# A change to a kernel

A Trainium2 kernel in raw Bass. Each change is traced through the code before it is run; then its result is given, and at the end why.

## The inputs

From the reference program:

~~~python
kernel_name = 'mk_adj_resnorm_d4_adj_r2_8c1f83'
~~~

The reference program's inputs, by name, type and shape:

~~~text
x: float32 [8, 1024, 128]
adj: float32 [8, 1024, 1024]
L0_gnn_Wq: float32 [128, 128]
L0_gnn_bq: float32 [128]
L0_gnn_Wk: float32 [128, 128]
L0_gnn_Wv: float32 [128, 128]
L0_gnn_bv: float32 [128]
L1_gnn_W: float32 [128, 128]
L1_gnn_b: float32 [128]
L2_gnn_W: float32 [128, 128]
L2_gnn_a: float32 [4, 64]
L3_gnn_B: float32 [128, 128]
~~~

## The kernel

This version passes the check below. Parts that the changes do not touch are left out, as marked.

~~~python
from contextlib import ExitStack
import concourse.bass as bass
from concourse import mybir
F32 = mybir.dt.float32
F16 = mybir.dt.float16
BF16 = mybir.dt.bfloat16
ALU = mybir.AluOpType
ACT = mybir.ActivationFunctionType
AX_X = mybir.AxisListType.X
RMAX = bass.bass_isa.ReduceOp.max
P = 128
EPS = 1e-5
NEG = 10000.0
STEEP = 1e20
# ... lines 15 to 19 left out
class Graph:
    def __init__(self, base, turn=None):
        self.base, self.turn = base, turn
        self.parity = base % 2
    def before(self, n=1):
        return Graph(self.base - n, self.turn)
    def count(self, per, k=0):
        n = self.base * per + k
        return n if self.turn is None else self.turn * (2 * per) + n
# ... lines 29 to 31 left out
def gnn_kernel(nc, x, adj, Wq, bq, Wk, WvT, bv, W1T, b1, W2, a2, B3, out):
    NB, N, D = x.shape
    T = N // P
    H = a2.shape[0]
    DH = D // H
    SCALE = float(D) ** -0.5
    VW = 2 * DH + 2
    HW = DH + 1
    assert D == P and T == 8 and NB % 2 == 0
    x_v = x.rearrange("b (t p) d -> b p t d", p=P)
    adj_v = adj.rearrange("b (t p) m -> b p t m", p=P)
# ... lines 43 to 64 stand in the diff
    OLDER = ("x2T", "wh", "sj", "mask", "c", "out3")
    ctx = ExitStack()
    with ctx:
        def sb(name, shape, dt):
            return ctx.enter_context(nc.sbuf_tensor(name, shape, dt))
        def sem(name):
            return ctx.enter_context(nc.semaphore(name))
        adjs = [sb(f"adj{p}", [P, T, N], F16) for p in range(2)]
        adjTs = [sb(f"adjT{p}", [P, T, N], F16) for p in range(2)]
# ... lines 74 to 84 left out
        x0 = sb("x0", [P, T, D], F32)
        x1 = sb("x1", [P, T, D], F32)
        x2 = sb("x2", [P, T, D], F32)
        x3 = sb("x3", [P, T, D], F32)
        parts1 = sb("parts1", [P, 3, T, D], BF16)
        xT = sb("xT", [P, N], F32)
        qT = sb("qT", [P, N], F32)
        x2T = sb("x2T", [P, N], F32)
        agg1T, agg3T = qT, x2T
        vparts = sb("vparts", [P, T, H, 3, VW], BF16)
        flat = vparts[:, :, :, :, :].rearrange("p t h s c -> p (t h s c)")
        qb, xb = flat[:, 0:N], flat[:, N:2 * N]
        parts3 = flat[:, 0:3 * N].rearrange("p (s t d) -> p s t d", s=3, d=D)
        vv = sb("vv", [P, T, D + 1], F32)
        wh = sb("wh", [P, T, D + 2 * H], F32)
        sjrow = sb("sjrow", [P, 2, N], F32)
        steps = sb("steps", [P, STEPS, N], BF16)
# ... lines 102 to 113 left out
        wqk = sb("wqk", [P, D], F32)
        wv_s = sb("wv_s", [P, D], F32)
        w1_s = sb("w1_s", [P, D], F32)
        b3_s = sb("b3_s", [P, D], F32)
# ... lines 118 to 120 left out
        bqcol = sb("bqcol", [P, 2], F32)
# ... lines 122 to 125 left out
        dcol = [sb(f"dcol{p}", [P, T], F32) for p in range(2)]
# ... lines 127 to 136 left out
        minussi = sb("minussi", [P, T, H], F32)
        stats = sb("stats", [P, T, 6], F32)
# ... lines 139 to 144 stand in the diff
        wv_in = sem("wv_in")
        bv_in = sem("bv_in")
        heads_in = sem("heads_in")
        late_in = sem("late_in")
        x_in = sem("x_in")
# ... lines 150 to 156 left out
        full = {n: sem(f"{n}_full") for n in
                ("xT", "q", "v", "at", "s", "st", "agg1", "out1", "x2T", "wh", "sj", "mask", "c", "agg3", "out3")}
        read = {n: sem(f"{n}_read") for n in full if n != "out3"}
# ... lines 160 to 173 left out
        y_made = [sem(f"y_made{n}") for n in range(4)]
        stats_made = [sem(f"stats_made{n}") for n in range(4)]
# ... lines 176 to 181 stand in the diff
        z1_made = sem("z1_made")
        mloc_made = sem("mloc_made")
# ... lines 184 to 187 left out
        vals_made = sem("vals_made")
        high_made = sem("high_made")
        rest_made = sem("rest_made")
        middle_made = sem("middle_made")
        low_made = sem("low_made")
# ... lines 193 to 200 left out
        def slot(kind, name, k):
            return ring[(ORDER[kind].index((name, k)) + SHIFT[kind]) % SLOTS]
# ... lines 203 to 206 left out
        def whole(slot_):
            return slot_[:, :, :].rearrange("p b c -> p (b c)")
        def by_tile(slot_):
            return whole(slot_).rearrange("p (t c) -> p t c", c=P)
# ... lines 211 to 220 left out
        def _(sp):
# ... lines 222 to 249 left out
            def store(g):
                for k in range(2):
                    ts = slice(4 * k, 4 * k + 4)
# ... lines 253 to 271 left out
        def _(pool):
            def load_adj(g):
                n = g.base if g.turn is None else g.turn * 2 + g.base
                for k in range(2):
                    ts = slice(4 * k, 4 * k + 4)
# ... lines 277 to 280 left out
            pool.affine_select(out=identf[:, :], in_=identf[:, :], compare_op=ALU.not_equal, fill=1.0,
                               base=0, pattern=[[-1, P]], channel_multiplier=1).then_inc(ident_made, 1)
# ... lines 283 to 285 left out
            pool.memset(vv[:, :, D:D + 1], 1.0).then_inc(pool_init, 1)
            pool.wait_ge(pool_init, 3)
            pool.wait_ge(bv_in, 16)
            def bias_x0(g):
                pool.wait_ge(full["xT"], g.count(1, 1))
                pool.tensor_tensor(x0[:, :, :], x0[:, :, :], bv_s[:, :].unsqueeze(1).broadcast_to([P, T, D]),
                                   ALU.add).then_inc(x0_biased, 1)
            def degree_of(g):
# ... lines 294 to 298 left out
                pool.tensor_tensor(dcol[g.parity][:, :], degree[:, :], powers[:, :, 0], ALU.pow).then_inc(degrees, 1)
            def rstd_of(layer, g, halves=range(2)):
                for k in halves:
                    ts = slice(4 * k, 4 * k + 4)
                    pool.wait_ge(meanvar_made[layer], g.count(2, k + 1))
                    pool.nop(nofuse=True)
                    pool.tensor_scalar(vareps[:, layer, ts], meanvar[:, layer, ts, 1], EPS, None, ALU.add)\
                        .then_inc(vareps_made[layer], 1)
# ... lines 307 to 312 stand in the diff
                pool.partition_all_reduce(mall[:, :], mloc[:, :], P, RMAX).then_inc(mall_made, 1)
            def values_of(kind, o, n):
                vals, hs = VALS[kind], PIECES[kind][n]
                if n == 0:
                    pool.wait_ge(ex_made, o.count(1, 1))
                    pool.nop(nofuse=True)
                    for m in range(2):
                        pool.tensor_copy(vals[:, :, :, m * HW + DH], ex[:, m, :, :]).then_inc(vals_made, 1)
                heads = wh[:, :, 0:D].rearrange("p t (h d) -> p t h d", h=H)
                for m in range(2):
                    at = m * HW
                    pool.tensor_tensor(vals[:, :, hs, at:at + DH], heads[:, :, hs, :],
                                       ex[:, m, :, hs].unsqueeze(3).broadcast_to([P, T, hs.stop - hs.start, DH]),
                                       ALU.mult).then_inc(vals_made, 1)
# ... lines 327 to 333 stand in the diff
                pieces = len(PIECES[kind])
                for n in range(pieces + 2):
# ... lines 336 to 341 left out
            def combine_heads(o):
                for h in range(H - 1):
                    pool.wait_ge(read["c"], o.count(2 * H, 2 * h + 2))
                    if h == 0:
                        pool.wait_ge(read["mask"], o.count(2, 2))
# ... lines 347 to 353 left out
                    pool.tensor_tensor(num2[:, :, :], cs[:, :, 0:HW], f[0], ALU.mult).then_inc(num_made, 1)
                    pool.wait_ge(num_made, o.count(4 * (H - 1), 4 * h + 1))
                    pool.tensor_tensor(num[:, :, :], num[:, :, :], f[1], ALU.mult).then_inc(num_made, 1)
                    pool.wait_ge(num_made, o.count(4 * (H - 1), 4 * h + 3))
                    pool.tensor_tensor(num[:, :, :], num[:, :, :], num2[:, :, :], ALU.add).then_inc(num_made, 1)
            def add_diagonal(g):
                pool.wait_ge(full["agg1"], g.count(2, 2))
                for t in range(T):
                    d = adjTs[g.parity][:, t, t * P:(t + 1) * P]
                    ins = pool.tensor_tensor(d, d, ident16[:, :], ALU.add)
                ins.then_inc(diag_added, 1)
            def step(kind, g):
                o = g.before()
# ... lines 367 to 375 stand in the diff
                if kind != "first":
                    combine_heads(o)
                    rstd_of(2, o)
                    if o.turn is not None or o.base < NB - 2:
# ... lines 380 to 388 left out
        def _(act):
            act.wait_ge(wqk_full, 1)
            act.activation(wqk[:, :], Z[:, 0, 0:D], ACT.Copy)
            act.activation(bqcol[:, 1:2], Z[:, 1, 0:1], ACT.Copy, scale=SCALE).then_inc(act_init, 1)
            act.wait_ge(act_init, 1)
            def sum_rows(g):
# ... lines 395 to 397 left out
                for t in range(T):
                    if t >= STEPS:
                        act.wait_ge(rowsums, g.count(T, t - STEPS + 1))
                    act.activation(steps[:, t % STEPS, :], adjs[g.parity][:, t, :], ACT.Copy,
                                   accum_out=rowacc[:, t:t + 1]).then_inc(rowsums, 1)
# ... lines 403 to 420 stand in the diff
                    act.activation(dst[:, c * 512:(c + 1) * 512], Z[:, c, :], ACT.Copy).then_inc(read[name], 1)
# ... lines 422 to 428 stand in the diff
                elif name == "wh":
                    take(kind, o, name, k, wh[:, 4 * k:4 * k + 4, :], quarters(src)[:, :, 0:D + 2 * H])\
                        .then_inc(read[name], 1)
                elif name == "sj":
                    take(kind, o, name, k, sjT, whole(src)[0:H, :]).then_inc(read[name], 1)
            def factors(o):
                act.wait_ge(exin_made, o.count(5, 5))
                act.activation(ex[:, :, :, :], exin[:, :, :, :], ACT.Exp).then_inc(ex_made, 1)
            def step_tile(kind, o, n):
                h, t = STEP_TILES[kind][n]
                if n >= STEPS:
                    was_h, was_t = STEP_TILES[kind][n - STEPS]
                    act.wait_ge(c_made, o.count(H * T, was_h * T + was_t + 1))
                if t == 0:
                    act.wait_ge(sj_in[h % 2], o.count(32, 16 * (h // 2) + 16))
                act.activation(steps[:, n % STEPS, :], sjrow[:, h % 2, :], ACT.Relu, bias=steepsi[:, t, h:h + 1],
                               scale=STEEP).then_inc(step_made, 1)
            def exp_tile(kind, g, n):
                act.wait_ge(full["st"], g.count(T, n + 1))
                if g.turn is not None or g.base > 0 or n >= 2:
                    act.wait_ge(probs_used, g.count(T, n - 1))
# ... lines 450 to 473 stand in the diff
                    take_sums("agg1", g, agg1T)
                if kind != "first":
                    take_sums("agg3", o, agg3T)
            program(act, step)
        @block.vector
        def _(dve):
            dve.wait_ge(ident_made, 2)
            dve.tensor_copy(ident16[:, :], identf[:, :]).then_inc(dve_init, 1)
            def project_heads():
                dve.wait_ge(heads_in, 32)
                heads = wext[:, 0:D].rearrange("p (h d) -> p h d", h=H)
                for n in range(2):
                    dve.tensor_tensor(rest[:, n * D:(n + 1) * D].rearrange("p (h d) -> p h d", h=H), heads,
                                      abc[:, :, n, :], ALU.mult).then_inc(dve_init, 1)
# ... lines 488 to 493 left out
            def make_maskb(g):
                if g.turn is not None or g.base > 0:
                    dve.wait_ge(full["st"], g.count(T))
                if g.turn is not None or g.base > 1:
                    dve.wait_ge(full["c"], g.before().count(2 * H, -2))
                for t in range(T):
                    if t % 4 == 0:
# ... lines 501 to 516 stand in the diff
                            .then_inc(guarded, 1)
            def row_maximum(kind, g, t):
                s = whole(slot(kind, "s", t))
# ... lines 520 to 522 left out
                dve.tensor_tensor_reduce(out=s, in0=s, in1=maskb[:, t, :], scale=1.0, scalar=LOWEST,
                                         op0=ALU.add, op1=ALU.max, accum_out=smax[:, t:t + 1]).then_inc(read["s"], 1)
            def guard_heads(o):
# ... lines 526 to 528 left out
                dve.wait_ge(read["wh"], o.count(2, 2))
                dve.tensor_reduce(mloc[:, :], si.rearrange("p t h -> p h t"), AX_X, ALU.max).then_inc(mloc_made, 1)
                dve.tensor_scalar(steepsi[:, :, :], si, STEEP, None, ALU.mult)
                dve.tensor_scalar(minussi[:, :, :], si, -1.0, None, ALU.mult).then_inc(minussi_made, 1)
                dve.wait_ge(mall_made, o.count(1, 1))
                dve.tensor_tensor(exin[:, 0, :, :], si, m, ALU.subtract).then_inc(exin_made, 1)
                dve.tensor_tensor(wsj[:, :, :], sj, m, ALU.add).then_inc(exin_made, 1)
                dve.wait_ge(exin_made, o.count(5, 1))
                dve.tensor_scalar(exin[:, 1, :, :], exin[:, 0, :, :], SLOPE2, None, ALU.mult).then_inc(exin_made, 1)
                dve.wait_ge(exin_made, o.count(5, 2))
                dve.tensor_scalar(exin[:, 2, :, :], wsj[:, :, :], 0.0, 1.0 - SLOPE2, ALU.min, ALU.mult)\
                    .then_inc(exin_made, 1)
                dve.tensor_scalar(exin[:, 3, :, :], wsj[:, :, :], 0.0, SLOPE2 - 1.0, ALU.max, ALU.mult)\
                    .then_inc(exin_made, 1)
# ... lines 543 to 558 stand in the diff
                        dve.wait_ge(full["c"], o.count(2 * H, 2))
                for t in tiles:
                    if (h, t) in STEP_TILES[kind]:
                        n = STEP_TILES[kind].index((h, t))
# ... lines 563 to 565 left out
                    else:
# ... lines 567 to 569 left out
                        dve.scalar_tensor_tensor(c_of[:, t, :], sjrow[:, h % 2, :], minussi[:, t, h:h + 1],
                                                 adjs[o.parity][:, t, :], ALU.is_ge, ALU.mult).then_inc(c_made, 1)
            def context(g, k):
                zq = quarters(Z)
                dve.wait_ge(probs_used, g.count(T, 4 * k + 4))
                dve.reciprocal(rden[:, 4 * k:4 * k + 4], zq[:, :, D]).then_inc(rden_made, 1)
                dve.wait_ge(rden_made, g.count(2, k + 1))
                if k == 0:
                    dve.wait_ge(x0_biased, g.count(1, 1))
                for j in range(4):
                    t = 4 * k + j
                    ins = dve.scalar_tensor_tensor(x1[:, t, :], zq[:, j, 0:D], rden[:, t:t + 1], x0[:, t, :],
                                                   ALU.mult, ALU.add)
                ins.then_inc(y_made[0], 1)
            def norm_stats(layer, g, xn, k):
                dve.wait_ge(y_made[layer], g.count(2, k + 1))
                for t in range(4 * k, 4 * k + 4):
                    ins = dve.bn_stats(stats[:, t, :], xn[:, t, :])
                ins.then_inc(stats_made[layer], 1)
                dve.wait_ge(stats_made[layer], g.count(2, k + 1))
                dve.nop(nofuse=True)
                for t in range(4 * k, 4 * k + 4):
                    ins = dve.bn_aggr(meanvar[:, layer, t, :], stats[:, t, :])
                ins.then_inc(meanvar_made[layer], 1)
            def norm_apply(layer, g, xn, k):
                dve.wait_ge(rstd_made[layer], g.count(2, k + 1))
                for t in range(4 * k, 4 * k + 4):
                    ins = dve.tensor_scalar(xn[:, t, :], xn[:, t, :], meanvar[:, layer, t, 0:1], rstd[:, layer, t:t + 1],
                                            ALU.subtract, ALU.mult)
                ins.then_inc(normed[layer], 1)
            def split_half(parts, k, src, done, g, per, at):
                left = rest[:, :].rearrange("p (t d) -> p t d", d=D)
                ts = slice(4 * k, 4 * k + 4)
                dve.tensor_copy(parts[:, 0, ts, :], src).then_inc(done, 1)
                dve.wait_ge(done, g.count(per, at + 1))
                dve.tensor_tensor(left, src, parts[:, 0, ts, :], ALU.subtract).then_inc(done, 1)
                dve.wait_ge(done, g.count(per, at + 2))
                dve.tensor_copy(parts[:, 1, ts, :], left).then_inc(done, 1)
                dve.wait_ge(done, g.count(per, at + 3))
                dve.tensor_tensor(parts[:, 2, ts, :], left, parts[:, 1, ts, :], ALU.subtract).then_inc(done, 1)
            def split_x1(g, k):
                dve.wait_ge(normed[0], g.count(2, k + 1))
# ... lines 612 to 621 stand in the diff
            def sums_of_masks(kind, o, k):
                dve.wait_ge(full["mask"], o.count(2, k + 1))
                if k == 0 and kind != "last":
                    dve.wait_ge(probs_used, o.count(T, 2 * T))
                dve.tensor_copy(msum[:, 4 * k:4 * k + 4, :], quarters(slot(kind, "mask", k))[:, :, 0:H * HW])\
                    .then_inc(read["mask"], 1)
            def sums_of_head(kind, o, h, k):
# ... lines 629 to 632 left out
                src = quarters(slot(kind, "c", n))[:, :, 0:3 * VW].rearrange("p t (s c) -> p t c s", s=3)
                dve.tensor_reduce(csum[:, h % 2, 4 * k:4 * k + 4, :], src, AX_X, ALU.add).then_inc(read["c"], 1)
            def combine_last_head(o, k):
                h, ts = H - 1, slice(4 * k, 4 * k + 4)
                dve.wait_ge(read["c"], o.count(2 * H, 2 * h + k + 1))
                if k == 0:
                    dve.wait_ge(read["mask"], o.count(2, 2))
# ... lines 640 to 649 left out
            def head_out(o, h, ts=slice(0, T)):
                cols, tiles = slice(h * DH, (h + 1) * DH), ts.stop - ts.start
# ... lines 652 to 658 left out
                dve.tensor_tensor(gatout[:, ts, :], num[:, ts, 0:DH], rgat[:, ts].unsqueeze(2).broadcast_to([P, tiles, DH]),
                                  ALU.mult).then_inc(gat_made, 1)
# ... lines 661 to 663 left out
                ins = dve.tensor_tensor(x3[:, ts, cols], gatout[:, ts, :], x2[:, ts, cols], ALU.add)
                if h == H - 1:
                    ins.then_inc(y_made[2], 1)
            def layer1_out(kind, g, k):
                s = by_tile(slot(kind, "out1", k))
                half = x2[:, 4 * k:4 * k + 4, :]
                dve.wait_ge(full["out1"], g.count(2, k + 1))
# ... lines 671 to 674 left out
                for j in range(4):
                    t = 4 * k + j
                    ins = dve.scalar_tensor_tensor(x2[:, t, :], s[:, j, :], rrow[:, t:t + 1], b1_s[:, :], ALU.mult, ALU.add)
                ins.then_inc(read["out1"], 1)
                dve.wait_ge(read["out1"], g.count(2, k + 1))
                dve.scalar_tensor_tensor(half, half, SLOPE1, half, ALU.mult, ALU.max).then_inc(z1_made, 1)
                dve.wait_ge(z1_made, g.count(2, k + 1))
                dve.tensor_tensor(half, half, x1[:, 4 * k:4 * k + 4, :], ALU.add).then_inc(y_made[1], 1)
# ... lines 683 to 688 stand in the diff
                                                   ALU.mult, ALU.add)
                ins.then_inc(y_made[3], 1)
            def finish_layer3(g):
                norm_stats(3, g, x3, 0)
                norm_stats(3, g, x3, 1)
                norm_apply(3, g, x3, 0)
                norm_apply(3, g, x3, 1)
# ... lines 696 to 721 left out
            def last_heads(kind, o):
                head_out(o, 0)
                for h in (2, 3):
                    sums_of_head(kind, o, h, 0)
                    if h == 3:
                        head_out(o, 2)
                        combine_last_head(o, 0)
                        head_out(o, 3, slice(0, 4))
                        norm_stats(2, o, x3, 0)
                    sums_of_head(kind, o, h, 1)
                    if h == 2:
                        head_out(o, 1)
# ... lines 734 to 742 stand in the diff
                    guard_heads(o)
                    layer2_of_last(o)
# ... lines 745 to 749 left out
                    norm_apply(3, o, x3, 1)
                    return
                dve.wait_ge(read["xT"], g.count(1, 1))
                dve.tensor_copy(xb, xT[:, :]).then_inc(xb_made, 1)
# ... lines 754 to 776 stand in the diff
                if kind == "full":
                    sums_of_masks(kind, o, 0)
                    mins(kind, o, 2)
# ... lines 780 to 805 left out
        def _(pe):
# ... lines 807 to 813 left out
            def claim(kind, g, name, k):
                n = ORDER[kind].index((name, k))
                if n >= SLOTS:
                    (was, j), of = ORDER[kind][n - SLOTS], g
                elif kind == "first":
                    return slot(kind, name, k)
                elif g.turn is None and g.base == 1:
                    (was, j), of = ORDER["first"][n - SLOTS], g.before()
                else:
                    (was, j), of = ORDER["full"][n - SLOTS], g.before()
                if was in OLDER:
                    of = of.before()
                if was == "out3":
                    pe.wait_ge(y_made[3], of.count(2, j + 1))
                else:
                    pe.wait_ge(read[was], of.count(PER[was], j + 1))
                return slot(kind, name, k)
            def transposes(kind, g, h, name, src):
                s = whole(claim(kind, h, name, 0))
# ... lines 833 to 858 stand in the diff
                    for half in adj_in[g.parity]:
                        pe.wait_ge(half, g.count_own(16, 16))
                for t in range(T):
                    last = pe.matmul(s[:, t, :], adjs[g.parity][:, t, m * P:(m + 1) * P], ident16[:, :],
                                     start=True, stop=True)
                last.then_inc(full["at"], 1)
            def guard_scores(kind, g, t):
                s = claim(kind, g, "s", t)
                if t == 0:
                    pe.wait_ge(xb_made, g.count(1, 1))
                    pe.wait_ge(qb_made, g.count(1, 1))
                for c in range(2):
                    last = pe.matmul(s[:, c, :], qb[:, t * P:(t + 1) * P], xb[:, c * 512:(c + 1) * 512],
                                     start=True, stop=True)
                last.then_inc(full["s"], 1)
            def head_inputs(kind, g, name, k):
                o = g.before()
                if name == "x2T":
                    pe.wait_ge(normed[1], o.count(2, 2))
# ... lines 878 to 892 left out
            def scores(kind, g, n):
                c = n // 4
                s = claim(kind, g, "st", n)
                for j in range(2):
                    kt = 2 * (n % 4) + j
                    if n % 4 == 0 and j == 0:
                        pe.wait_ge(guarded, g.count(T, 4 * c + 4))
                    for q in range(4):
                        pe.matmul(s[:, j, q * P:(q + 1) * P], maskb[:, 4 * c + q, kt * P:(kt + 1) * P],
                                  ident16[:, :], start=q == 0, stop=False, skip_group_check=True)
                    last = pe.matmul(s[:, j, :], xT[:, kt * P:(kt + 1) * P], qT[:, c * 512:(c + 1) * 512],
                                     start=False, stop=True, skip_group_check=True)
                last.then_inc(full["st"], 1)
            def context(g, n):
                c = n // 4
                zq = quarters(Z)
                if n == 0:
                    pe.wait_ge(read["v"], g.count(1, 1))
                    if g.turn is not None or g.base > 1:
                        pe.wait_ge(read["agg3"], g.before(2).count(2, 2))
                    if g.turn is not None or g.base > 0:
                        pe.wait_ge(read["agg1"], g.count(1))
                elif n == 4:
                    pe.wait_ge(y_made[0], g.count(2, 1))
                pe.wait_ge(read["st"], g.count(T, n + 1))
                for j in range(2):
                    kt = 2 * (n % 4) + j
                    for q in range(4):
                        last = pe.matmul(zq[:, q, 0:D + 1], probs[:, n % 2, j, q * P:(q + 1) * P], vv[:, kt, :],
                                         start=kt == 0 and q % 2 == 0, stop=kt == T - 1, skip_group_check=True)
                last.then_inc(probs_used, 1)
            def mask_sums(kind, g, k):
# ... lines 925 to 931 stand in the diff
                        for part in range(3):
                            last = pe.matmul(s[:, j, 0:H * HW], adjs[o.parity][:, t, jt * P:(jt + 1) * P],
# ... lines 934 to 936 left out
            def head_sums(kind, g, n):
# ... lines 938 to 940 left out
                s = quarters(claim(kind, g, "c", n))
                for j in range(4):
                    jt = 4 * (n % 2) + j
# ... lines 944 to 955 stand in the diff
                            pe.wait_ge(*second_half)
# ... lines 957 to 966 stand in the diff
                for j in range(4):
                    t = 4 * k + j
                    last = pe.matmul(s[:, j, :], aggT[:, t * P:(t + 1) * P], weights[:, :], start=True, stop=True)
                last.then_inc(full[out], 1)
            def layer1(kind, g):
                pe.wait_ge(split1, g.count(8, 4))
# ... lines 973 to 1004 stand in the diff
                        if name == "mask":
                            mask_sums(kind, g, k)
                        elif name == "c":
                            head_sums(kind, g, k)
# ... lines 1009 to 1017 stand in the diff
    import numpy as _np
# ... lines 1019 to 1040 left out
~~~

## The check

Each version is built for the chip and then run in the instruction-level simulator with its race detector on. The run must end, and the outputs must be finite and agree with the reference within bounds. A version can fail by a data race, a semaphore race, a deadlock, NaN or inf, wrong values, a read of memory that it has not written, or a refusal by the build. The simulator fills memory that was never written with NaN and refuses most reads of bytes that still belong to an earlier tile.

## Change 1, to the kernel above

~~~diff
--- before.py
+++ after.py
@@ -43,22 +43,27 @@
     out_v = out.rearrange("b (t p) d -> b p t d", p=P)
     sj_dram = nc.dram_tensor("sj_rows", (H, N), F32).ap()
     at, s_groups = [("at", m) for m in range(T)], [("s", t) for t in range(T)]
-    project_groups = [("xT", 0), at[0], at[1], ("q", 0), at[2], at[3], ("v", 0)]
     heads_up = [("x2T", 0), ("wh", 0), ("wh", 1), ("sj", 0)]
     heads_last = [("x2T", 0), ("sj", 0), ("wh", 0), ("wh", 1)]
-    mixed = [at[4], s_groups[0], at[5], s_groups[1], at[6], heads_up[0], s_groups[2], at[7], heads_up[1],
-             s_groups[3], heads_up[2], s_groups[4], heads_up[3]] + s_groups[5:]
+    opening = [("xT", 0), at[0], at[1], ("q", 0), at[2], ("v", 0), heads_up[0], s_groups[0], at[3],
+               heads_up[1], s_groups[1], heads_up[2], s_groups[2], heads_up[3], s_groups[3], s_groups[4]]
+    first_opening = [("xT", 0), ("q", 0), ("v", 0)] + s_groups[:5]
     soft = [("st", g) for g in range(T)]
+    between_scores = s_groups[5:] + at[4:] + [None]
+    first_between = s_groups[5:] + at[0:5]
+    softmax = [group for pair in zip(soft, between_scores) for group in pair if group]
+    first_softmax = [group for pair in zip(soft, first_between) for group in pair]
     gat = [("mask", 0), ("mask", 1)] + [("c", g) for g in range(2 * H)]
-    first_soft = [group for n in range(T) for group in (soft[n], at[n])]
     ORDER = {
-        "first": [("xT", 0), ("q", 0), ("v", 0)] + s_groups + first_soft + [("out1", 0), ("out1", 1)],
-        "full": project_groups + mixed + soft + gat + [("out1", 0), ("out1", 1), ("out3", 0), ("out3", 1)],
+        "first": first_opening + first_softmax + at[5:] + [("out1", 0), ("out1", 1)],
+        "full": opening + softmax + gat + [("out1", 0), ("out1", 1), ("out3", 0), ("out3", 1)],
         "last": heads_last + gat[2:6] + gat[:2] + gat[6:] + [("out3", 0), ("out3", 1)],
     }
     every_tile = [(h, t) for h in range(H) for t in range(T)]
     STEP_TILES = {"full": every_tile, "last": [(h, t) for h, t in every_tile if t % 4 != 3]}
-    PIECES = {"full": [slice(0, H)], "last": [slice(h, h + 1) for h in range(H)]}
+    NP = 2
+    PACE = [0, 2, 2, 3, 3, 2, 2, 3]
+    PIECES = {"full": [slice(0, H // 2), slice(H // 2, H)], "last": [slice(h, h + 1) for h in range(H)]}
     SLOTS = 3
     assert len(ORDER["full"]) % SLOTS == 0
     SHIFT = {"first": -len(ORDER["first"]) % SLOTS, "full": 0, "last": 0}
@@ -139,6 +144,7 @@
         meanvar = sb("meanvar", [P, 4, T, 2], F32)
         vareps = sb("vareps", [P, 4, T], F32)
         rstd = sb("rstd", [P, 4, T], F32)
+        drstd = sb("drstd", [P, T], F32)
         ring = [ctx.enter_context(nc.psum_tensor(f"ring{s}", [P, 2, 512], F32)) for s in range(SLOTS)]
         Z = ctx.enter_context(nc.psum_tensor("Z", [P, 2, 512], F32))
         qk_in = sem("qk_in")
@@ -176,6 +182,7 @@
         meanvar_made = [sem(f"meanvar_made{n}") for n in range(4)]
         vareps_made = [sem(f"vareps_made{n}") for n in range(4)]
         rstd_made = [sem(f"rstd_made{n}") for n in range(4)]
+        drstd_made = sem("drstd_made")
         normed = [sem(f"normed{n}") for n in range(4)]
         split1 = sem("split1")
         split3 = sem("split3")
@@ -307,6 +314,10 @@
                     pool.wait_ge(vareps_made[layer], g.count(2, k + 1))
                     pool.tensor_tensor(rstd[:, layer, ts], vareps[:, layer, ts], powers[:, 0:4, 0], ALU.pow)\
                         .then_inc(rstd_made[layer], 1)
+                    if layer == 2:
+                        pool.wait_ge(rstd_made[2], g.count(2, k + 1))
+                        pool.tensor_tensor(drstd[:, ts], rstd[:, 2, ts], dcol[g.parity][:, ts], ALU.mult)\
+                            .then_inc(drstd_made, 1)
             def largest_si(o):
                 pool.wait_ge(mloc_made, o.count(1, 1))
                 pool.nop(nofuse=True)
@@ -327,7 +338,7 @@
             def take_off(kind, o, n, minus, into, part_made, made):
                 hs = PIECES[kind][n]
                 v = VALS[kind][:, :, hs, :]
-                pool.wait_ge(part_made, o.count(1, n + 1))
+                pool.wait_ge(part_made, o.count(NP, n + 1))
                 pool.tensor_tensor(v if into is None else vparts[:, :, hs, into, :], v, vparts[:, :, hs, minus, :],
                                    ALU.subtract).then_inc(made, 1)
             def split_values(kind, o):
@@ -367,9 +378,11 @@
                 if kind != "last":
                     bias_x0(g)
                 if kind != "first":
+                    if kind == "full" and (g.turn is not None or g.base > 1):
+                        rstd_of(3, o.before())
                     largest_si(o)
                     split_values(kind, o)
-                    if g.turn is not None or g.base > 1:
+                    if kind == "last":
                         rstd_of(3, o.before())
                 if kind != "last":
                     rstd_of(0, g)
@@ -403,18 +416,6 @@
             def take(kind, g, name, k, dst, src):
                 act.wait_ge(full[name], g.count(PER[name], k + 1))
                 return act.activation(dst, src, ACT.Copy)
-            def project(kind, g):
-                for name, k in project_groups if kind == "full" else [("xT", 0), ("q", 0), ("v", 0)]:
-                    if name == "xT":
-                        take(kind, g, "xT", 0, xT[:, :], whole(slot(kind, "xT", 0))).then_inc(read["xT"], 1)
-                    elif name == "q":
-                        act.wait_ge(full["q"], g.count(1, 1))
-                        act.activation(qT[:, :], whole(slot(kind, "q", 0)), ACT.Identity, bias=bqcol[:, 1:2], scale=SCALE)\
-                            .then_inc(read["q"], 1)
-                    elif name == "v":
-                        take(kind, g, "v", 0, vv[:, :, 0:D], by_tile(slot(kind, "v", 0))).then_inc(read["v"], 1)
-                    else:
-                        take_group(kind, g, name, k)
             def take_sums(name, g, dst):
                 for c in range(2):
                     act.wait_ge(full[name], g.count(2, c + 1))
@@ -422,7 +423,14 @@
             def take_group(kind, g, name, k):
                 o = g.before()
                 src = slot(kind, name, k)
-                if name == "at":
+                if name == "xT":
+                    take(kind, g, name, k, xT[:, :], whole(src)).then_inc(read[name], 1)
+                elif name == "q":
+                    act.wait_ge(full["q"], g.count(1, 1))
+                    act.activation(qT[:, :], whole(src), ACT.Identity, bias=bqcol[:, 1:2], scale=SCALE).then_inc(read["q"], 1)
+                elif name == "v":
+                    take(kind, g, name, k, vv[:, :, 0:D], by_tile(src)).then_inc(read[name], 1)
+                elif name == "at":
                     take(kind, g, name, k, adjTs[g.parity][:, k, :], whole(src)).then_inc(read[name], 1)
                 elif name == "x2T":
                     take(kind, o, name, k, x2T[:, :], whole(src)).then_inc(read[name], 1)
@@ -450,24 +458,29 @@
                 act.activation(probs[:, n % 2, :, :], slot(kind, "st", n)[:, :, :], ACT.Exp).then_inc(read["st"], 1)
             def step(kind, g):
                 o = g.before()
-                if kind != "last":
-                    project(kind, g)
-                for name, k in {"first": [], "full": mixed, "last": heads_last}[kind]:
+                for name, k in {"first": first_opening, "full": opening, "last": heads_last}[kind]:
                     take_group(kind, g, name, k)
+                made = 0
                 if kind == "last":
                     factors(o)
                 else:
                     for n in range(T):
                         exp_tile(kind, g, n)
                         if kind == "first":
-                            take_group(kind, g, "at", n)
-                        elif n == 0:
-                            factors(o)
-                        else:
-                            step_tile(kind, o, 2 * n - 2)
-                            step_tile(kind, o, 2 * n - 1)
+                            take_group(kind, g, *first_between[n])
+                        elif n < T - 1:
+                            take_group(kind, g, *between_scores[n])
+                        if kind == "full":
+                            if n == 0:
+                                factors(o)
+                            for n_step in range(made, made + PACE[n]):
+                                step_tile(kind, o, n_step)
+                            made += PACE[n]
+                    if kind == "first":
+                        for k in range(5, T):
+                            take_group(kind, g, "at", k)
                 if kind != "first":
-                    for n in range(0 if kind == "last" else 2 * T - 2, len(STEP_TILES[kind])):
+                    for n in range(made, len(STEP_TILES[kind])):
                         step_tile(kind, o, n)
                 if kind != "last":
                     sum_rows(g)
@@ -501,16 +514,16 @@
                         dve.wait_ge(adj_in[g.parity][t // 4], g.count_own(16, 16))
                     dve.tensor_scalar(maskb[:, t, :], adjs[g.parity][:, t, :], NEG, -NEG, ALU.mult, ALU.add)\
                         .then_inc(maskb_made, 1)
-            def guards(kind, g):
-                for n in range(T + 2):
-                    if n < T:
+            def guards(kind, g, tiles):
+                for n in range(tiles.start, tiles.stop + 2):
+                    if n < tiles.stop:
                         row_maximum(kind, g, n)
-                    if 1 <= n < T + 1:
+                    if tiles.start < n <= tiles.stop:
                         t = n - 1
                         dve.wait_ge(read["s"], g.count(T, t + 1))
                         dve.tensor_scalar(guard[:, t:t + 1], smax[:, t:t + 1], TO_EIGHTS, -TO_EIGHTS, ALU.add, ALU.add)\
                             .then_inc(guard_made, 1)
-                    if n >= 2:
+                    if n >= tiles.start + 2:
                         t = n - 2
                         dve.wait_ge(guard_made, g.count(T, t + 1))
                         dve.tensor_scalar(maskb[:, t, :], maskb[:, t, :], guard[:, t:t + 1], None, ALU.subtract)\
@@ -543,16 +556,16 @@
             def take_part(kind, o, n, part):
                 hs = PIECES[kind][n]
                 if part == 0:
-                    dve.wait_ge(vals_made, o.count(4, 2 * n + 4))
+                    dve.wait_ge(vals_made, o.count(2 + 2 * NP, 2 * n + 4))
                 else:
-                    dve.wait_ge(rest_made, o.count(1, n + 1))
+                    dve.wait_ge(rest_made, o.count(NP, n + 1))
                 dve.tensor_copy(vparts[:, :, hs, part, :], VALS[kind][:, :, hs, :])\
                     .then_inc((high_made, middle_made)[part], 1)
             def mins(kind, o, h, tiles=range(T)):
                 c_of = (C_OF if kind == "full" else C_LAST)[h]
                 if kind == "full":
                     if h == 1:
-                        dve.wait_ge(low_made, o.count(1, 1))
+                        dve.wait_ge(low_made, o.count(NP, NP))
                     elif h == 2 and (o.turn is not None or o.base < NB - 1):
                         dve.wait_ge(full["st"], o.count(T, 2 * T))
                     elif h == 3:
@@ -612,10 +625,11 @@
                 split_half(parts1, k, x1[:, 4 * k:4 * k + 4, :], split1, g, 8, 4 * k)
             def split_x3(o, k):
                 left = rest[:, :].rearrange("p (t d) -> p t d", d=D)
-                dve.wait_ge(normed[2], o.count(2, k + 1))
+                dve.wait_ge(drstd_made, o.count(2, k + 1))
                 for j in range(4):
                     t = 4 * k + j
-                    ins = dve.tensor_scalar(left[:, j, :], x3[:, t, :], dcol[o.parity][:, t:t + 1], None, ALU.mult)
+                    ins = dve.tensor_scalar(left[:, j, :], x3[:, t, :], meanvar[:, 2, t, 0:1], drstd[:, t:t + 1],
+                                            ALU.subtract, ALU.mult)
                 ins.then_inc(split3, 1)
                 dve.wait_ge(split3, o.count(10, 5 * k + 1))
                 split_half(parts3, k, left, split3, o, 10, 5 * k + 1)
@@ -683,6 +697,7 @@
             def layer3_out(kind, o, k):
                 s = by_tile(slot(kind, "out3", k))
                 dve.wait_ge(full["out3"], o.count(2, k + 1))
+                dve.wait_ge(normed[2], o.count(2, k + 1))
                 for j in range(4):
                     t = 4 * k + j
                     ins = dve.scalar_tensor_tensor(x3[:, t, :], s[:, j, :], dcol[o.parity][:, t:t + 1], x3[:, t, :],
@@ -734,9 +749,10 @@
                 combine_last_head(o, 1)
                 head_out(o, 3, slice(4, T))
                 norm_stats(2, o, x3, 1)
-                for k in range(2):
-                    norm_apply(2, o, x3, k)
-                    split_x3(o, k)
+                split_x3(o, 0)
+                split_x3(o, 1)
+                norm_apply(2, o, x3, 0)
+                norm_apply(2, o, x3, 1)
             def step(kind, g):
                 o = g.before()
                 if kind == "last":
@@ -754,23 +770,36 @@
                 make_maskb(g)
                 dve.wait_ge(read["q"], g.count(1, 1))
                 dve.tensor_copy(qb, qT[:, :]).then_inc(qb_made, 1)
-                guards(kind, g)
+                finish = g.turn is not None or g.base > 1
+                if finish:
+                    norm_stats(3, o.before(), x3, 0)
+                guards(kind, g, range(0, 2))
+                if finish:
+                    norm_stats(3, o.before(), x3, 1)
+                guards(kind, g, range(2, 5))
                 if kind == "first":
+                    guards(kind, g, range(5, T))
                     project_heads()
                 else:
                     guard_heads(o)
+                    if finish:
+                        norm_apply(3, o.before(), x3, 0)
+                        norm_apply(3, o.before(), x3, 1)
+                    guards(kind, g, range(5, 6))
                     mins(kind, o, 0, range(0, 2))
                     take_part(kind, o, 0, 0)
-                    mins(kind, o, 0, range(2, 6))
+                    guards(kind, g, range(6, 7))
+                    mins(kind, o, 0, range(2, 4))
+                    take_part(kind, o, 1, 0)
                     take_part(kind, o, 0, 1)
+                    guards(kind, g, range(7, T))
+                    mins(kind, o, 0, range(4, 7))
+                    take_part(kind, o, 1, 1)
                 context(g, 0)
                 norm_stats(0, g, x1, 0)
                 if kind == "full":
-                    mins(kind, o, 0, range(6, T))
-                    mins(kind, o, 1, range(0, 4))
-                    if g.turn is not None or g.base > 1:
-                        finish_layer3(o.before())
-                    mins(kind, o, 1, range(4, T))
+                    mins(kind, o, 0, range(7, T))
+                    mins(kind, o, 1)
                 norm_apply(0, g, x1, 0)
                 context(g, 1)
                 norm_stats(0, g, x1, 1)
@@ -833,26 +862,23 @@
                 for t in range(T):
                     last = pe.transpose(s[:, t * P:(t + 1) * P], src[:, t, :], identf[:, :])
                 last.then_inc(full[name], 1)
-            def project(kind, g):
-                for name, k in project_groups if kind == "full" else [("xT", 0), ("q", 0), ("v", 0)]:
-                    if name == "xT":
-                        pe.wait_ge(x_in, g.count(16, 16))
-                        transposes(kind, g, g, "xT", x0)
-                    elif name == "q":
-                        s = claim(kind, g, "q", 0)
-                        pe.wait_ge(read["xT"], g.count(1, 1))
-                        for c in range(2):
-                            last = pe.matmul(s[:, c, :], wqk[:, :], xT[:, c * 512:(c + 1) * 512], start=True, stop=True)
-                        last.then_inc(full["q"], 1)
-                    elif name == "v":
-                        s = by_tile(claim(kind, g, "v", 0))
-                        if kind == "first":
-                            pe.wait_ge(wv_in, 16)
-                        for t in range(T):
-                            last = pe.matmul(s[:, t, :], xT[:, t * P:(t + 1) * P], wv_s[:, :], start=True, stop=True)
-                        last.then_inc(full["v"], 1)
-                    else:
-                        transpose_adj(kind, g, k)
+            def project(kind, g, name):
+                if name == "xT":
+                    pe.wait_ge(x_in, g.count(16, 16))
+                    transposes(kind, g, g, "xT", x0)
+                elif name == "q":
+                    s = claim(kind, g, "q", 0)
+                    pe.wait_ge(read["xT"], g.count(1, 1))
+                    for c in range(2):
+                        last = pe.matmul(s[:, c, :], wqk[:, :], xT[:, c * 512:(c + 1) * 512], start=True, stop=True)
+                    last.then_inc(full["q"], 1)
+                else:
+                    s = by_tile(claim(kind, g, "v", 0))
+                    if kind == "first":
+                        pe.wait_ge(wv_in, 16)
+                    for t in range(T):
+                        last = pe.matmul(s[:, t, :], xT[:, t * P:(t + 1) * P], wv_s[:, :], start=True, stop=True)
+                    last.then_inc(full["v"], 1)
             def transpose_adj(kind, g, m):
                 s = by_tile(claim(kind, g, "at", m))
                 if m == 0:
@@ -925,7 +951,7 @@
                 o = g.before()
                 s = quarters(claim(kind, g, "mask", k))
                 if k == 0:
-                    pe.wait_ge(low_made, o.count(1, len(PIECES[kind])))
+                    pe.wait_ge(low_made, o.count(NP, len(PIECES[kind])))
                 for j in range(4):
                     jt = 4 * k + j
                     for t in range(T):
@@ -944,12 +970,12 @@
                     for t in range(T):
                         if n % 2 == 0 and j == 0:
                             if kind == "last" and t == 0:
-                                pe.wait_ge(low_made, o.count(1, h + 1))
+                                pe.wait_ge(low_made, o.count(NP, h + 1))
                             pe.wait_ge(c_made, o.count(H * T, h * T + t + 1))
                         last = pe.matmul(s[:, j, 0:3 * VW], c_of[:, t, jt * P:(jt + 1) * P],
                                          vparts[:, t, h, :, :], start=t == 0, stop=t == T - 1)
                 last.then_inc(full["c"], 1)
-            def aggregate(kind, g, of, agg, out, parts, mat, second_half, aggT, weights):
+            def aggregate(kind, g, of, agg, out, parts, mat, second_half, aggT, weights, inside=None):
                 for c in range(2):
                     for t in range(T):
                         if c == 0 and t == 4:
@@ -957,10 +983,11 @@
                         for part in range(3):
                             last = pe.matmul(Z[:, c, :], parts[:, part, t, :], mat[:, t, c * 512:(c + 1) * 512],
                                              start=t == 0 and part == 0, stop=t == T - 1 and part == 2)
+                        if c == 0 and t == 1 and inside:
+                            inside()
                         if c == 1 and t == 3:
                             times_weights(kind, g, of, agg, out, aggT, weights, 0)
                     last.then_inc(full[agg], 1)
-                times_weights(kind, g, of, agg, out, aggT, weights, 1)
             def times_weights(kind, g, of, agg, out, aggT, weights, k):
                 s = by_tile(claim(kind, g, out, k))
                 pe.wait_ge(read[agg], of.count(2, k + 1))
@@ -973,32 +1000,30 @@
                 pe.wait_ge(y_made[0], g.count(2, 2))
                 pe.wait_ge(read["at"], g.count(T, T))
                 aggregate(kind, g, g, "agg1", "out1", parts1, adjTs[g.parity], (split1, g.count(8, 8)), agg1T, w1_s)
+            def finish_layer1(kind, g):
+                times_weights(kind, g, g, "agg1", "out1", agg1T, w1_s, 1)
             def layer3(kind, g):
                 o = g.before()
                 pe.wait_ge(split3, o.count(10, 5))
                 pe.wait_ge(diag_added, o.count(1, 1))
-                aggregate(kind, g, o, "agg3", "out3", parts3, adjTs[o.parity], (split3, o.count(10, 10)), agg3T, b3_s)
+                aggregate(kind, g, o, "agg3", "out3", parts3, adjTs[o.parity], (split3, o.count(10, 10)), agg3T, b3_s,
+                          None if kind == "last" else lambda: finish_layer1(kind, g))
+                times_weights(kind, g, o, "agg3", "out3", agg3T, b3_s, 1)
             def step(kind, g):
+                for name, k in {"first": first_opening, "full": opening, "last": heads_last}[kind]:
+                    group(kind, g, name, k)
                 if kind != "last":
-                    project(kind, g)
-                for name, k in {"first": s_groups, "full": mixed, "last": heads_last}[kind]:
-                    if name == "at":
-                        transpose_adj(kind, g, k)
-                    elif name == "s":
-                        guard_scores(kind, g, k)
-                    else:
-                        head_inputs(kind, g, name, k)
-                if kind != "last":
-                    scores(kind, g, 0)
-                    for n in range(1, T):
-                        if kind == "first":
-                            transpose_adj(kind, g, n - 1)
+                    between = between_scores if kind == "full" else first_between
+                    for n in range(T):
                         scores(kind, g, n)
-                        context(g, n - 1)
-                    if kind == "first":
-                        transpose_adj(kind, g, T - 1)
+                        if between[n]:
+                            group(kind, g, *between[n])
+                        if n >= 1:
+                            context(g, n - 1)
                     context(g, T - 1)
                 if kind == "first":
+                    for m in range(5, T):
+                        transpose_adj(kind, g, m)
                     pe.wait_ge(late_in, 48)
                 else:
                     for name, k in ORDER[kind]:
@@ -1009,9 +1034,19 @@
                 if kind != "last":
                     layer1(kind, g)
                 if kind == "first":
+                    finish_layer1(kind, g)
                     pe.wait_ge(dve_init, 5)
                 else:
                     layer3(kind, g)
+            def group(kind, g, name, k):
+                if name in ("xT", "q", "v"):
+                    project(kind, g, name)
+                elif name == "at":
+                    transpose_adj(kind, g, k)
+                elif name == "s":
+                    guard_scores(kind, g, k)
+                else:
+                    head_inputs(kind, g, name, k)
             program(pe, step)
 _INS = ['x', 'adj', 'Wq', 'bq', 'Wk', 'WvT', 'bv', 'W1T', 'b1', 'W2', 'a2', 'B3']
 def kernel(**inputs):
~~~

### Trace

**Step 1, the hunks in order.**
- ORDER: `opening`, `first_opening`, `between_scores` and `first_between` replace the old lists. Groups s5..s7 and at4..at7 now sit between the `st` groups on the ring. NP=2, PACE and PIECES change; "full" gets two head pieces.
- `drstd` [P,T] and semaphore `drstd_made` are new.
- Pool: `rstd_of` writes `drstd` for layer 2; `take_off` counts by NP; `rstd_of(3)` moves ahead of `largest_si` for "full".
- ACT: `project` is folded into `take_group`; the loop uses PACE.
- DVE: `guards` takes a tile range; `take_part` and `mins` count by NP; `split_x3` works on raw x3 with `drstd`; `layer3_out` waits on `normed[2]`; `last_heads` and `step` are reordered.
- PE: `project` by name; `mask_sums` and `head_sums` count by NP; `aggregate` gets `inside`; `finish_layer1` and `group` are new.

**Step 2, ring arithmetic.** "full" has 16 + 15 + 10 + 4 = 45 groups, a multiple of 3. "first" has 8 + 16 + 3 + 2 = 29, shift 1. PE issues in this order: out1 0 within layer 1, out1 1 from `inside()`, then out3 0 and out3 1. `between_scores` has 3 + 4 + 1 = 8 entries, the last None, and both engines skip it (`if between[n]`, `elif n < T - 1`). The claim order matches the issue order.

**Step 3, Z banks between agg1 and agg3.** Can agg3's first half overwrite Z[:,0] before ACT has read agg1's? `times_weights(..., 0)` inside agg1 waits `read[agg]` for (2,1) before layer 3 starts. Bank 1 is protected by `finish_layer1`, which waits (2,2) at c=0, t=1, before any c=1 matmul. Does `layer1_out` on DVE block `split_x3`, on which layer 3 waits? `layer1_out` overwrites x2, which `head_out(o, 3, ...)` still reads in `last_heads`; `split_x3` is in that same function, so it comes first. This closes.

**Step 4, drstd.** Pool waits `rstd_made[2]` (2,k+1), multiplies by `dcol`, and increments `drstd_made`; `split_x3` waits that, and through it `meanvar_made[2]`. (x3 − mean)·rstd·dcol equals the old product. `norm_apply(2)` follows both splits on DVE, and `layer3_out` waits `normed[2]`. All operands are SBUF, legal for Pool. The next write of `drstd` needs `meanvar_made[2]` of the next graph, which DVE increments after these reads.

**Step 5, value counts.** "full" makes 2 copies + 2·2 products = 6 = 2+2·NP. Piece 0 waits 4, piece 1 waits 6. `low_made` reaches 2 per graph, and `mins` h=1 waits (NP,NP). "last" counts from o.base·6 and o.base·2. Consistent. The body of the `split_values` loop is left out.

**Step 6, does "full" deadlock?** scores(0) needs guarded 4; DVE guards tiles 0..4 from s0..s4, all in `opening`. s5 (index 17) claims after s3, s6 (19) after st0, s7 (21) after st1. scores(2) (20) needs s5 read, which `guards(kind, g, range(5, 6))` does after `guard_heads`. The latter's `mall_made` follows Pool's `rstd_of(3)`, fed by both `norm_stats(3)` issued before it. ACT makes steps 0,1 at n=1, steps 2,3 at n=2, and 4,5,6 at n=3. DVE consumes 0,1, then 2,3, then 4..6 before `context(g, 0)`. scores(4) needs guarded 8, given by `guards(range(7, T))` before that. At n=7 exp precedes steps 14..16. No cycle is found.

**Step 7, who still reads the bytes that `take_part` writes?** The printed aliases are
`flat = vparts[:, :, :, :, :].rearrange("p t h s c -> p (t h s c)")`, `qb, xb = flat[:, 0:N], flat[:, N:2 * N]` and `parts3 = flat[:, 0:3 * N].rearrange("p (s t d) -> p s t d", s=3, d=D)`.
So qb is elements 0..1023 and xb 1024..2047 of vparts. The heads loops (`for h in (2, 3)`, last head H − 1) give H=4, DH=32, VW=66. One t spans 4·3·66 = 792 elements; one head spans 198.

`take_part(kind, o, 0, 0)` writes `vparts[:, :, 0:2, 0, :]`:
- t=0: 0..65 and 198..263, in qb.
- t=1: 792..857, and 990..1055, which crosses from qb into xb.
- t=2: 1584..1649 and 1782..1847, in xb.

`guard_scores` for tile t reads `qb[:, t * P:(t + 1) * P]` and all of xb. Tile 6 reads qb 768..895 and tile 7 reads 896..1023, and each reads xb 1024..2047. So s6 overlaps at 792..857 and in xb, and s7 overlaps at 990..1023 and in xb.

Formerly `guards(kind, g)` ran all eight tiles before the first `take_part`; DVE's wait for s7 ordered every PE read before the write. That order has gone: `take_part(kind, o, 0, 0)` now stands before `guards(kind, g, range(6, 7))` and `guards(kind, g, range(7, T))`.

**Step 8, does any other wait order s6 and s7 before that write?** The last waits of DVE before `take_part(0,0)` are these:
- `guards(5,6)` waits for s5, which PE issues before scores(1) and s6.
- `mins(kind, o, 0, range(0, 2))` consumes ACT's steps 0 and 1, issued at n=1 after exp_tile(1). That one waits `full["st"]` 2, i.e. scores(1). PE issues s6 after scores(1): `scores(kind, g, n)` and then `group(kind, g, *between[n])`.
- `take_part` itself waits `vals_made` 4, from Pool after `ex_made`, from ACT `factors` at n=0. That reaches only st0 and the heads' inputs.

None of these follows s6's matmuls, still less s7's, which come after context(0) and scores(2) on PE. The reverse direction is open too: `guard_scores` waits `xb_made` and `qb_made` only at t=0, and claims only its ring slot. The Trainium skill's overview says the engines run in parallel and are ordered only through semaphores, so DVE's writes and PE's reads of these bytes are unordered.

The later `take_part(1,0)` and `take_part(0,1)` also run before `guards(7, T)`, so they conflict with s7 as well.

**Step 9, does the first step escape?** kind "first" runs all guards and has no `take_part`. The first "full" step, g.base=1, already has the conflict, so every run meets it.

**Step 10, weighing.** Counts, ring, Z banks, `drstd` and progress hold on the printed lines. The vparts overlap is unordered on every schedule. Its values could also be corrupted, but s only feeds a softmax guard that is subtracted, so a value fault is less sure than the race report. The forecast is a data race on SBUF between DVE's `tensor_copy` into vparts and PE's guard score matmuls reading qb/xb for tiles 6 and 7.

Verdict before the run: it fails with a data race (chance of passing: 4 in 100).

### Result

The version failed with a data race.

~~~text
RaceCondition: Single-core race (core 0)
WRITE(vparts) without proper synchronization with prior op READ(vparts) which is PE instruction #421, but this WRITE is only synchronized with PE instructions through #400.
Prior Instruction I-5604 :  PE Matmult wait:S[st_read]>=10 out=[dt.float32@ring0_set:[[1024, 128], [1, 512]]] in=[dt.bfloat16@vparts_set+1024:[[6336, 128], [1, 512]], dt.bfloat16@vparts_set+896:[[6336, 128], [1, 128]]] start_tensor_calc=True stop_tensor_calc=True tile_size=(128, 128) tile_position=(0, 0) 
Current Instruction I-2332 : DVE TensorCopy wait:S[vals_made]>=4 out=[dt.bfloat16@vparts_set:[[6336, 128], [792, 8], [198, 2], [1, 66]]] in=[dt.float32@cmat_set+4096:[[8192, 128], [264, 8], [1, 132]]]  update:S[high_made]++1
~~~

## Trying a fix

Step 7 found this: DVE's `tensor_copy` at `vals_made` 4 is `take_part(kind, o, 0, 0)`. PE #421 reads `vparts` at 896 and 1024, tile 7's `qb` and `xb`; DVE is synchronized only through #400. Every `take_part` must follow `guards(kind, g, range(7, T))`; moving them needs no SBUF.

~~~diff
--- before.py
+++ after.py
@@ -788,11 +788,11 @@
                     guards(kind, g, range(5, 6))
                     mins(kind, o, 0, range(0, 2))
-                    take_part(kind, o, 0, 0)
                     guards(kind, g, range(6, 7))
                     mins(kind, o, 0, range(2, 4))
+                    guards(kind, g, range(7, T))
+                    take_part(kind, o, 0, 0)
                     take_part(kind, o, 1, 0)
+                    mins(kind, o, 0, range(4, 7))
                     take_part(kind, o, 0, 1)
-                    guards(kind, g, range(7, T))
-                    mins(kind, o, 0, range(4, 7))
                     take_part(kind, o, 1, 1)
                 context(g, 0)
~~~

DVE's wait for s7, likely in `row_maximum`, now precedes every part copy, and Pool's `take_off` writes follow through `high_made` and `middle_made`. Guards and mins keep their mutual order, and s7 needs no value part, so no new cycle appears. Both rest parts still precede `context(g, 0)` and the `low_made` wait. The counts and the SBUF total are unchanged. The main risk is a second fault, hidden by the first, in the moved layer-3 work. Chance of passing: 77 in 100.

The patched version failed with a data race.

~~~text
RaceCondition: Single-core race (core 0)
WRITE(rest) without proper synchronization with prior op READ(rest) which is DVE instruction #310, but this WRITE is only synchronized with DVE instructions through #309.
Prior Instruction I-2585 : DVE TensorTensor wait:S[split3]>=4 out=[dt.bfloat16@vparts_set+2048:[[6336, 128], [1, 512]]] in=[dt.float32@rest_set:[[512, 128], [1, 512]], dt.bfloat16@vparts_set+1024:[[6336, 128], [1, 512]]] op=AluOpType.subtract  update:S[split3]++1
[cut]
~~~

### A second try, on top of the first

The first fault is gone; another that it hid now shows. The prior read, DVE #310, waits for `split3` 4 and is the closing subtract of `split_half` in `split_x3(o, 0)`: it reads all of `rest` and raises `split3` to 5. The current instruction is cut from the message; by the code it is the first `dve.tensor_scalar(left[:, j, :], ...)` of `split_x3(o, 1)`, overwriting `rest`. Formerly `norm_apply(2, o, x3, 1)` stood between, and the wait for its `normed[2]` increment covered #310. Change 1 put the two splits together and waits only for `drstd_made`, whose chain ends in `meanvar_made[2]`, raised before both. The second split must wait for `split3` 5. A wait there keeps the deferred `norm_apply`. The later `norm_apply` calls are safe: `split_half` waits for `split3` 6, after every read of x3.

~~~diff
--- before.py
+++ after.py
@@ -627,4 +627,6 @@
                 left = rest[:, :].rearrange("p (t d) -> p t d", d=D)
                 dve.wait_ge(drstd_made, o.count(2, k + 1))
+                if k == 1:
+                    dve.wait_ge(split3, o.count(10, 5))
                 for j in range(4):
                     t = 4 * k + j
~~~

The wait names the exact increment of DVE #310, so all four overwrites of `rest` follow its read. It is an earlier increment of the same engine and depends on nothing later, so it cannot deadlock, and `split3` still counts ten per graph. Step g.base=1 is the first to reach this code; a same-engine overlap could still hide in the moved layer-3 statistics of g.base=2 or in the left-out lines of the last step, which holds the chance down. Chance of passing: 77 in 100.

The patched version passed the check.

The run confirms both mends together; it was not run on a chip. They cure both faults, but give up the copies that change 1 put before `guards(kind, g, range(7, T))`. Try 1's "must" is too strict: the part copies need a wait that follows s7's matmuls, for which a bare wait for `full["s"]` would also do, and bytes for qb and xb outside `vparts` would need no such wait. Its wait for s7 guesses at left-out lines. Try 2's "`split_half` waits for `split3` 6" is false: `split_x3` does.

## Why change 1 failed

Before the change, `guards(kind, g)` took the row maxima of all eight s groups before any `take_part`. The deciding rule is from the overview of the Trainium skill: engines run in parallel and only semaphores order them, so unsynchronised access to one memory is a real hazard. A chip could read overwritten guard operands; not run.

The second fault shows that the check also wants an order (a wait or an explicit drain) between two compute instructions of DVE, when the later overwrites what the earlier reads. A wait for the reader's own increment, or for that of a later compute instruction of that engine, supplies it. The runs do not show that a chip would go wrong without this second wait.

The trace in hindsight. The forecast was right, and by the real cause. Step 7 decided it with the alias arithmetic, and step 8 showed that DVE's waits reach only scores(1); the message confirms both. That limit also leaves s6 unordered, as the trace said, though the message names only tile 7.

Step 4 passed over `rest`, and step 10 repeated that the `drstd` part holds. The first try showed that this omission fails by itself once the first race is gone: the change drops the `normed[2]` wait that put half 1's write of `rest` after half 0's last read.

Step 7's "DVE's wait for s7" and step 8's use of the steps consumed by `mins` rest partly on left-out lines, and so does step 3's claim that `split_x3` "comes first" before `layer1_out`. The failing run of the change did not settle the progress steps, because it stopped at the race. The patched version passed with those lines, apart from the moved part copies and the added wait. The value effect is not run.

To carry over. When a change moves a write ahead of work that used to finish first, or drops a wait in front of a write, list every alias of the written buffer, compute the overlapping elements, and check that the waits before the write follow the last reader on each engine, the writer's own included.
